# A change to a kernel

A Trainium2 kernel in Tile. Each change is traced through the code before it is run; then its result is given, and at the end why.

## The reference

~~~python
import numpy as np
import jax
import jax.numpy as jnp
def _softmax(x, axis=-1):
    return jax.nn.softmax(x, axis=axis)
def _gelu(x):
    return jax.nn.gelu(x, approximate=True)
def _silu(x):
    return jax.nn.silu(x)
def _sigmoid(x):
    return jax.nn.sigmoid(x)
def _layernorm(x, axis=-1, eps=1e-05):
    m = jnp.mean(x, axis=axis, keepdims=True)
    v = jnp.var(x, axis=axis, keepdims=True)
    return (x - m) / jnp.sqrt(v + eps)
def _scatter_add(tgt, idx, src, axis=0):
    return tgt.at[idx].add(src)
def _segment_sum(src, seg, n):
    return jax.ops.segment_sum(src, seg, n)
kernel_name = 'mk_gnn_resnorm_d1_gnn_r8_304728'
def setup_inputs(seed: int=0):
    np.random.seed(seed)
    _w = jnp.asarray
    def _rec_inputs():
        import jax
        import jax.numpy as jnp
        _gk = jax.random.key(seed)
        x = -0.000202 + 1 * jax.random.normal(jax.random.fold_in(_gk, 1), (12500, 64), jnp.float32)
        src = jax.random.randint(jax.random.fold_in(_gk, 2), (400000,), 0, 12500, jnp.int32)
        dst = jax.random.randint(jax.random.fold_in(_gk, 3), (400000,), 0, 12500, jnp.int32)
        _o = jnp.argsort(dst, stable=True)
        src = src[_o]
        dst = dst[_o]
        edge_attr_16 = 0.000196303 + 1.00016 * jax.random.normal(jax.random.fold_in(_gk, 11), (400000, 16), jnp.float32)
        return (x, src, dst, edge_attr_16)
    x, src, dst, edge_attr_16 = _rec_inputs()
    def _L0_gnn_setup():
        import jax, jax.numpy as jnp
        import numpy as np
        N_NODES = 12500
        N_EDGES = 200000
        HIDDEN = 64
        EDGE_DIM = 16
        key = jax.random.key(seed)
        ks = jax.random.split(key, 9)
        x = jax.random.normal(ks[0], (N_NODES, HIDDEN), dtype=jnp.float32)
        edge_index = jax.random.randint(ks[1], (2, N_EDGES), 0, N_NODES, dtype=jnp.int32)
        edge_attr = jax.random.normal(ks[2], (N_EDGES, EDGE_DIM), dtype=jnp.float32)
        s1 = 1.0 / np.sqrt(HIDDEN * 2 + EDGE_DIM)
        s2 = 1.0 / np.sqrt(HIDDEN)
        s3 = 1.0 / np.sqrt(HIDDEN * 2)
        W1 = jax.random.uniform(ks[3], (HIDDEN * 2 + EDGE_DIM, HIDDEN), jnp.float32, -s1, s1)
        b1 = jax.random.uniform(ks[4], (HIDDEN,), jnp.float32, -s1, s1)
        W2 = jax.random.uniform(ks[5], (HIDDEN, HIDDEN), jnp.float32, -s2, s2)
        b2 = jax.random.uniform(ks[6], (HIDDEN,), jnp.float32, -s2, s2)
        W3 = jax.random.uniform(ks[7], (HIDDEN * 2, HIDDEN), jnp.float32, -s3, s3)
        b3 = jax.random.uniform(ks[8], (HIDDEN,), jnp.float32, -s3, s3)
        return {'x': x, 'edge_index': edge_index, 'edge_attr': edge_attr, 'W1': W1, 'b1': b1, 'W2': W2, 'b2': b2, 'W3': W3, 'b3': b3}
    _L0_gnn_all = _L0_gnn_setup()
    _L0_gnn_in = {k: v for k, v in _L0_gnn_all.items() if k in ('W1', 'b1', 'W2', 'b2', 'W3', 'b3')}
    del _L0_gnn_all
    return {'x': x, 'src': src, 'dst': dst, 'edge_attr_16': edge_attr_16, 'L0_gnn_W1': _L0_gnn_in['W1'], 'L0_gnn_b1': _L0_gnn_in['b1'], 'L0_gnn_W2': _L0_gnn_in['W2'], 'L0_gnn_b2': _L0_gnn_in['b2'], 'L0_gnn_W3': _L0_gnn_in['W3'], 'L0_gnn_b3': _L0_gnn_in['b3']}
def reference(x, src, dst, edge_attr_16, L0_gnn_W1, L0_gnn_b1, L0_gnn_W2, L0_gnn_b2, L0_gnn_W3, L0_gnn_b3):
    import jax
    import jax.numpy as jnp
    def _L0_gnn_ref(x, edge_index, edge_attr, W1, b1, W2, b2, W3, b3):
        import jax, jax.numpy as jnp
        import numpy as np
        N_NODES = 12500
        N_EDGES = 200000
        HIDDEN = 64
        EDGE_DIM = 16
        src, dst = (edge_index[0], edge_index[1])
        m_in = jnp.concatenate([x[src], x[dst], edge_attr], axis=-1)
        h = jax.nn.silu(m_in @ W1 + b1)
        messages = jax.nn.silu(h @ W2 + b2)
        agg = jax.ops.segment_sum(messages, dst, num_segments=x.shape[0])
        node_in = jnp.concatenate([x, agg], axis=-1)
        return jax.nn.silu(node_in @ W3 + b3)
    edge_index = jnp.stack([src, dst])
    x = _layernorm(x + _L0_gnn_ref(x, edge_index, edge_attr_16, L0_gnn_W1, L0_gnn_b1, L0_gnn_W2, L0_gnn_b2, L0_gnn_W3, L0_gnn_b3), axis=-1)
    return x
_drawn_inputs = setup_inputs
def setup_inputs(seed=0):
    import zlib
    import numpy as np
    out = dict(_drawn_inputs(seed))
    spreads = {}
    factors = {}
    for name, (base, spread) in spreads.items():
        noise = np.random.default_rng([zlib.crc32(name.encode()), seed]).standard_normal(out[name].shape)
        drawn = base * np.exp(spread * noise) if base else spread * noise
        out[name] = jnp.asarray(drawn.astype(out[name].dtype))
    for name, factor in factors.items():
        out[name] = (out[name] * factor).astype(out[name].dtype)
    return out
~~~

## The kernel

This version passes the check below. Parts that the changes do not touch are left out, as marked.

~~~python
from contextlib import ExitStack
import concourse.bass as bass
import concourse.tile as tile
from concourse import mybir
from concourse.bass import ds
from concourse.masks import make_identity
from concourse._compat import with_exitstack
F32 = mybir.dt.float32
BF16 = mybir.dt.bfloat16
I32 = mybir.dt.int32
U8 = mybir.dt.uint8
U16 = mybir.dt.uint16
AF = mybir.ActivationFunctionType
OP = mybir.AluOpType
AX = mybir.AxisListType
PSUM = bass.MemoryType.PSUM
DRAM = bass.MemoryType.DRAM
ENG = mybir.EngineType
P = 128
G = 4
CT = 24
OT = 8
S = 48
SCT = 240
AHEAD = 3
SECOND = 2
# ... lines 27 to 33 stand in the diff
ACOLS = (36, 28)
VCOLS = (32, 0, 32, 32)
BASES = 16
PCOLS = 56
BATCH = 16
ROWS = (33, 2)
VRATE = (5, 2)
LOADS = (12, 32)
AADDR = 15744
TADDR = AADDR + 7360
PLANE = 25024
XADDR = TADDR + PLANE
X2ADDR = TADDR + 3 * PLANE
PHASE = 1536
OVER = 304
TURNS = tuple(range(51, 387, 48))
QUIET = 2
DRAIN = 8
LAG = CT * P // 32
AHEADS = 256
U = 125
NACC = 4
GAHEAD = 2
@with_exitstack
def kernel_body(
    ctx: ExitStack,
    tc: tile.TileContext,
# ... lines 61 to 67 stand in the diff
    src_pair: bass.AP,
    dst_c: bass.AP,
    dst_row: bass.AP,
    attr_t: bass.AP,
    attr_2: bass.AP,
    base: bass.AP,
    w1: bass.AP,
    b1: bass.AP,
    w2: bass.AP,
    b2: bass.AP,
    w3: bass.AP,
    b3: bass.AP,
    out: bass.AP,
    edges: int,
):
    nc = tc.nc
    N, D = x.shape
    const = ctx.enter_context(tc.tile_pool(name="const", bufs=1))
    dram = ctx.enter_context(tc.tile_pool(name="dram", bufs=1, space=DRAM))
    pa = dram.tile([N, D], F32, name="pa")
    badi = const.tile([1, 1], I32, name="badi")
    ident = const.tile([P, P], F32, name="ident")
    make_identity(nc, ident)
    identb = const.tile([P, P], BF16, name="identb")
    nc.vector.tensor_copy(identb, ident)
    twice = const.tile([P, 3, D], BF16, name="twice")
    nc.vector.memset(twice, 0.0)
    for s in range(2):
        h = slice(s * D, (s + 1) * D)
# ... lines 97 to 106 stand in the diff
    A = attr_t.shape[0]
    TILES = edges // P
    NO = base.shape[1]
    STEP = CT * P * N // edges
    assert 2 * (S + A) == P and N + S <= NP
    E = 2 * S
    const = ctx.enter_context(tc.tile_pool(name="fconst", bufs=1))
    fast = ctx.enter_context(tc.tile_pool(name="fast", bufs=1))
    scp = ctx.enter_context(tc.tile_pool(name="scp", bufs=2))
    srcs = {}
    def sources(k, part=None):
        n = min(SCT, TILES - k * SCT)
        if k not in srcs:
            srcs[k] = scp.tile([P, SCT], I32, name="sc")
        p = part or slice(0, n)
        nc.sync.dma_start(srcs[k][:, p], src_c[:, k * SCT + p.start:k * SCT + p.stop])
    sources(0, slice(0, CT))
    bib = fast.tile([33, NO], I32, name="bi")
    bi, bi8 = bib[0:1, :], bib[32:33, :]
    nc.sync.dma_start(bi, base)
    w1ab = const.tile([D, 2, D], F32, name="w1ab")
    nc.sync.dma_start(w1ab, w1[0:2 * D, :].rearrange("(s k) m -> k s m", k=D))
    dcp = ctx.enter_context(tc.tile_pool(name="dcp", bufs=2))
    dcs = {}
    def dests(k, part=None):
        n = min(SCT, TILES - k * SCT)
        if k not in dcs:
            dcs[k] = dcp.tile([P, SCT], I32, name="dc")
        p = part or slice(0, n)
        nc.sync.dma_start(dcs[k][:, p], dst_c[:, k * SCT + p.start:k * SCT + p.stop])
    dests(0, slice(0, CT))
    NA = PHASE + OVER
    agg = fast.tile([P, NA], F32, name="agg")
    left = agg[0:1, 0:2 * D].rearrange("o (s k) -> o s k", s=2)
    nc.scalar.dma_start(left[:, 0, :], b2.rearrange("(o k) -> o k", o=1))
    nc.scalar.dma_start(left[:, 1, :], b3.rearrange("(o k) -> o k", o=1))
    w1d = const.tile([P, P], F32, name="w1d")
    nc.vector.memset(w1d, 0.0)
    w2d = const.tile([P, P], F32, name="w2d")
    nc.vector.memset(w2d, 0.0)
    w3s = const.tile([P, D], F32, name="w3s")
    for s in range(2):
# ... lines 149 to 165 stand in the diff
    resident(0)
    for s in range(2):
        h = slice(s * D, (s + 1) * D)
        nc.scalar.dma_start(w2d[h, h], w2)
    resident(XC)
    w3x = const.tile([P, D], F32, name="w3x")
    nc.vector.memset(w3x, 0.0)
    b3r = const.tile([P, G, D], BF16, name="b3r")
    nc.vector.memset(b3r, 0.0)
    b2p = const.tile([3, 2, D], BF16, name="b2p")
    for s in range(3):
        part = agg[0:1, (2 + s) * D:(3 + s) * D].bitcast(BF16).rearrange("o (s k) -> o s k", s=2)
        nc.vector.tensor_copy(part, left)
        if s < 2:
            nc.vector.tensor_tensor(left, left, part, op=OP.subtract)
        nc.scalar.dma_start(b2p[s:s + 1], part)
    b2r = const.tile([P, OT, D], BF16, name="b2r")
    nc.vector.memset(b2r, 0.0)
    one3 = const.tile([P, P], BF16, name="one3")
    nc.vector.memset(one3, 0.0)
    nc.vector.memset(one3[:3], 1.0)
    ones = const.tile([1, P], F32, name="ones")
    nc.vector.memset(ones, 1.0)
    onec = const.tile([P, 1], F32, name="onec")
    nc.vector.memset(onec, 1.0)
    zero = const.tile([P, 1], F32, name="zero")
    nc.vector.memset(zero, 0.0)
    mis = ctx.enter_context(tc.tile_pool(name="mis", bufs=1, space=PSUM))
    def table(c):
        n = min(8 * P, N - c)
        ps = mis.tile([P, 8, D], F32, name="mm")
        k = (n + P - 1) // P
        for i in range(k):
            o = c + i * P
            m = min(P, NB - o)
            nc.tensor.matmul(ps[:m, i, :], stage[:D, o:o + m], w1ab[:, 0, :], start=True, stop=True)
        j = c // (8 * P) % RB
        t = v[:, 2 * j:2 * j + 2].rearrange("p a i d -> p (a i) d")
        f = n // P
        if f:
            nc.scalar.copy(t[:, :f], ps[:, :f])
            nc.scalar.dma_start(pa[c:c + f * P, :].rearrange("(i p) d -> p i d", p=P), t[:, :f])
        if n % P:
            nc.scalar.copy(t[:n % P, f], ps[:n % P, f])
            nc.scalar.dma_start(pa[c + f * P:c + n, :], t[:n % P, f, :])
# ... lines 211 to 213 left out
    nc.gpsimd.iota(rowi, pattern=[[1, S]], base=0, channel_multiplier=0)
    coli = fast.tile([P, 1], I32, name="coli")
    nc.gpsimd.iota(coli, pattern=[[0, 1]], base=0, channel_multiplier=1)
# ... lines 217 to 226 left out
    wps = ctx.enter_context(tc.tile_pool(name="wps", bufs=1, space=PSUM))
# ... lines 228 to 234 left out
    assert N - 1 - len(TURNS) * PHASE <= NA - S
    for k, (o, behind) in enumerate(zip(TURNS, TURNS[1:] + (NO,)), 1):
        assert o // (CT // OT) * STEP >= k * PHASE + LAG
        assert (o - 1) // (CT // OT) * STEP + AHEADS <= k * PHASE + OVER - S
# ... lines 239 to 241 left out
    def relative(k, a, b):
# ... lines 243 to 246 left out
        if f > a:
            nc.vector.tensor_tensor(rel[:, a:f].rearrange("p (c t) -> p c t", t=OT),
                                    dc[:, a:f].rearrange("p (c t) -> p c t", t=OT),
                                    wb[:, z + a // OT:z + f // OT, None].to_broadcast([P, (f - a) // OT, OT]), op=OP.subtract)
# ... lines 251 to 257 left out
    nc.vector.tensor_copy(w1bb[:D], w1ab[:, 1:2, :].to_broadcast([D, 2, D]))
    nc.sync.dma_start(w1bb[D + 1:, :, :], b1.rearrange("(o s k) -> o s k", o=1, s=1).to_broadcast([1, 2, D]))
# ... lines 260 to 264 left out
    xw = []
    for k in range(3):
        t = fast.tile([P, P], F32, name=f"xw{k}")
        nc.vector.memset(t, 0.0)
        for q in range(2):
            nc.sync.dma_start(t[E + q * A:E + (q + 1) * A, q * D:(q + 1) * D], w1[2 * D:2 * D + A, :])
        xw.append(t)
    octs = []
    for c in range(-(-TILES // CT)):
        t1 = min(TILES, (c + 1) * CT)
        octs += [(c, t, min(OT, t1 - t), t == c * CT, t + OT >= t1) for t in range(c * CT, t1, OT)]
    with tc.tile_pool(name="gat", bufs=AHEAD + 2) as gat, \
            tc.tile_pool(name="hot", bufs=2) as hot, \
            tc.tile_pool(name="ehp", bufs=THIRD + 3) as ehp, \
            tc.tile_pool(name="work", bufs=SECOND + 1) as work, \
            tc.tile_pool(name="msg", bufs=THIRD - SECOND + 1) as msg, \
            tc.tile_pool(name="ps1", bufs=2, space=PSUM) as ps1, \
            tc.tile_pool(name="ps2", bufs=1, space=PSUM) as ps2, \
            tc.tile_pool(name="psh", bufs=1, space=PSUM) as psh, \
            tc.tile_pool(name="psa", bufs=1, space=PSUM) as psa, \
            tc.tile_pool(name="px", bufs=1) as px, tc.tile_pool(name="pxi", bufs=1) as pxp, \
            tc.tile_pool(name="cx", bufs=6) as cx, tc.tile_pool(name="cxi", bufs=6) as cxi, \
            tc.tile_pool(name="rx", bufs=2) as rx, tc.tile_pool(name="rxi", bufs=2) as rxi, \
            tc.tile_pool(name="nx", bufs=2) as nx, tc.tile_pool(name="nv", bufs=1) as nv:
        got, loaded, made = {}, {}, {}
        tabb = tab.bitcast(U8)
        pxi = pxp.tile([65, 2 * P], I32, name="pxi")
        start = fast.tile([1, 8], F32, name="start")
        nc.vector.memset(start[:, 0:4], float(XADDR))
        nc.vector.memset(start[:, 4:8], float(X2ADDR))
        def shares(eng, o):
            if o < (ABEGIN if eng == ENG.Activation else VBEGIN):
                return (0, 0, 0, 0)
            if eng == ENG.Activation:
                return ACOLS
            n = (o + 1 - VBEGIN) * VRATE[0] // VRATE[1] - (o - VBEGIN) * VRATE[0] // VRATE[1]
            return VCOLS if n == 3 else VCOLS[:3] + (0,)
        def filled(o, b):
            return PCOLS * len(range(PICK + (b - PICK) % 2, o, 2))
        def whole(o):
            return min(filled(o, b) // P for b in range(2))
        counts = {}
        for eng in (ENG.Activation, ENG.DVE):
# ... lines 308 to 314 stand in the diff
            for o in range(len(octs) - QUIET - 2):
                if (whole(o) if eng == ENG.PE else counts[eng][o] // (2 * P)) > len(pairs[eng]):
                    pairs[eng].append(o + 2)
        slots = {o: [eng for eng in pairs if o in pairs[eng]] for o in range(len(octs))}
        cols, indices = {}, {}
        def picked(j, b):
            return banks[b][:, P + j % 2 * P:P + (j % 2 + 1) * P].rearrange("p (e s) -> p e s", s=2)
        def pick(o, part):
# ... lines 323 to 329 stand in the diff
                if j >= len(pairs[ENG.PE]):
                    return
                n = min(hi - c, P - e0, BATCH)
                _, regs = nc.values_load_multi_w_load_instructions(
# ... lines 334 to 341 stand in the diff
                c += n
        def place(o):
            j = whole(o)
            if whole(o + 1) == j or j >= len(pairs[ENG.PE]):
                return
            t = cols[ENG.PE, pairs[ENG.PE][j]] = px.tile([P, P], F32, name="px")
            for b in range(2):
                nc.vector.tensor_reduce(t[:, b * D:(b + 1) * D], picked(j, b), AX.X, OP.add)
        def columns(o, eng, part):
            lo = counts[eng][o] + sum(shares(eng, o)[:part])
            hi, most = lo + shares(eng, o)[part], LOADS[eng == ENG.DVE]
            while lo < hi:
                j, e0 = lo // (2 * P), lo % (2 * P)
                if j >= len(pairs[eng]):
                    return
                n = min(hi - lo, 2 * P - e0, most)
                key = eng, pairs[eng][j]
                if key not in cols:
                    cols[key] = cx.tile([P, P], F32, name="cx")
                t = cols[key].bitcast(U16)
                _, regs = nc.values_load_multi_w_load_instructions(
                    indices[eng, j][0:1, e0:e0 + n], engines=(eng,), min_val=XADDR,
                    max_val=X2ADDR + 2 * (N - 1), skip_runtime_bounds_check_because="src names a node")
                def word(i, p, h):
                    a = TADDR + h * PLANE
                    at = (regs[i] - a).with_bounds(min_val=0, max_val=2 * (N - 1), guaranteed_mod_val=0, out_of_modulus=2)
                    return tabb[p, h:h + 2, ds(at, 2)].bitcast(U16).rearrange("p h o -> p (h o)")
                for i in range(n):
                    e = e0 + i
                    k = e // 8 * 4 + e % 4
                    if eng == ENG.Activation:
                        p = slice(e % 8 // 4 * D, (e % 8 // 4 + 1) * D)
                        nc.scalar.activation(t[p, 2 * k:2 * k + 2], word(i, slice(0, D), 1), AF.Copy)
                    elif e % 8 < 4:
                        nc.vector.tensor_tensor(t[:, 2 * k:2 * k + 2], word(i, slice(0, P), 1), word(i + 4, slice(0, P), 3), op=OP.max)
                lo += n
        rpairs = []
        def rcount(o):
            return max(0, o - RAW) * ROWS[0] // ROWS[1]
        for o in range(RAW, len(octs) - 2):
            if rcount(o) >= 2 * P * (len(rpairs) + 1):
                rpairs.append(o + 1)
        single, rindex, rowreg = {}, {}, []
        pab = pa[:, :].bitcast(U8).rearrange("n d -> (n d)")
        def rows(o):
            for n in range(rcount(o), rcount(o + 1)):
# ... lines 388 to 393 left out
                if not rowreg:
                    _, rowreg[:] = nc.values_load_multi_w_load_instructions(
                        rindex[j][0:1, e:e + 32], engines=(ENG.SP,), min_val=0, max_val=4 * D * (N - 1),
# ... lines 397 to 402 left out
        def rload(o):
            yes, j = rbegun(o)
            if yes:
                rindex[j] = rxi.tile([1, 2 * P], I32, name="rxi")
                e = (octs[rpairs[j]][1] + 2 * len(slots[rpairs[j]])) * P
                nc.sync.dma_start(rindex[j], src_row[:, e:e + 2 * P])
# ... lines 409 to 420 left out
        def index(o):
            for eng, j in begun(o):
# ... lines 423 to 427 left out
                nc.sync.dma_start(t, src_pair[:, e:e + 2 * P])
                indices[eng, j] = t
        def address(o):
            for eng, j in begun(o):
# ... lines 432 to 436 left out
                nc.vector.scalar_tensor_tensor(t, t, 2.0, start[:, None, :].to_broadcast([1, P // 4, 8]), op0=OP.mult, op1=OP.add)
        winrow, winreg = {}, {}
        xt2b = xt2.bitcast(U8)
        banks = [psa.tile([P, 512], F32, name=f"pg{k}") for k in range(2)]
        def gather(o):
# ... lines 442 to 446 left out
            for i in range(n):
                if i // 2 < len(slots[o]) + (o in rpairs):
                    continue
                nc.gpsimd.indirect_dma_start(
                    out=ga[:, i, :], out_offset=None, in_=x if o < RAW else pa[:, :],
                    in_offset=bass.IndirectOffsetOnAxis(ap=sc[:, i:i + 1], axis=0))
            got[o] = ga
        def bases(eng, o):
            n = min(BASES if eng == ENG.SP else 4, NO - o)
            at, least, most = (bi8, 0, 8 * (N - 1)) if eng == ENG.SP else (bi, AADDR, AADDR + 4 * (NA - S))
# ... lines 457 to 474 left out
        def load(c, o0=0, o1=CT // OT):
            if c not in loaded:
                loaded[c] = hot.tile([P, CT // 2 * P], F32, name="oh")
            e = slice(o0 * OT // 2 * P, o1 * OT // 2 * P)
            d = slice(c * CT // 2 * P + e.start, c * CT // 2 * P + e.stop)
            nc.sync.dma_start(loaded[c][E:, e], attr_2[:, d])
        hots = {}
        def compare_nodes(o):
# ... lines 483 to 486 left out
            def compare(i, k, s, w):
                at = t0 + 2 * i + s
                nc.vector.tensor_tensor(eh[:, i:i + k, :, s:s + w], row[:, None, :, None].to_broadcast([P, k, S, w]),
                                        rel[:, at:at + k * w].rearrange("p (i s) -> p i s", s=w)[:, :, None, :].to_broadcast([P, k, S, w]),
# ... lines 491 to 497 left out
        def turn(o):
# ... lines 499 to 502 left out
            for i in range(k):
                nc.tensor.matmul(ph[:E, i, :], eh[:, i, :, 1], identb,
# ... lines 505 to 514 left out
        def first_layer(o):
# ... lines 516 to 521 left out
            if o < RAW:
# ... lines 523 to 527 left out
                for i in range(c, k):
                    nc.tensor.transpose(pt[:, i, :], ga[:, 2 * i:2 * i + 2, :].rearrange("p s d -> p (s d)"), ident)
                xg = msg.tile([P, OT // 2, P], F32, name="m")
                nc.vector.tensor_copy(xg[:, c:k], pt[:, c:k])
                nc.tensor.matmul(p1[:, c:k], w1d, xg[:, c:k], start=False, stop=True, skip_group_check=True)
            else:
                c = len(slots[o])
                for i in range(c, k):
                    g2 = single.pop(o) if o in rpairs and i == c else ga[:, 2 * i:2 * i + 2, :]
                    nc.tensor.matmul(p1[:, i, :], g2.rearrange("p s d -> p (s d)"), ident,
# ... lines 538 to 575 left out
        groups = [(c, min(G * P, N - c)) for c in range(0, N, G * P)]
        assert PHASE % (G * P) == 0 and N <= len(TURNS) * PHASE + NA
# ... lines 578 to 591 left out
        def node_begin(q, acc):
            p = groups[q][1] // G
            assert p * G == groups[q][1]
# ... lines 595 to 597 left out
        def node_slice(q, i, k):
# ... lines 599 to 601 left out
            nc.sync.dma_start(t[:D], xg[:, c + i * w:c + (i + 1) * w])
# ... lines 603 to 627 left out
        def root(q0, q1):
            a = slice(spot(q0), spot(q0) + (q1 - q0) * G)
            nc.scalar.activation(rstd[:, a], mv[:, a, 1], AF.Sqrt, bias=eps)
        def inverse(q0, q1):
            a = slice(spot(q0), spot(q0) + (q1 - q0) * G)
# ... lines 633 to 635 left out
            vi = v[:p, q % (2 * RB), i, :]
            j = spot(q) + i
            nc.vector.tensor_scalar(vi, vi, mv[:p, j, 0:1], rstd[:p, j:j + 1], op0=OP.subtract, op1=OP.mult)
        def store(q):
            c, n = groups[q]
            to, p = out[c:c + n, :].rearrange("(p i) d -> p i d", i=G), n // G
            for a, b in ((0, p // 16 * 16), (p // 16 * 16, p)):
                if b > a:
                    nc.sync.dma_start(to[a:b], v[a:b, q % (2 * RB)])
        due = [-(-(c + n + LAG) // STEP) for c, n in groups]
        NCH = octs[-1][0] + 1
        lead = {c: o for o, (c, t, n, first, last) in enumerate(octs) if first}
        todo = {}
        def later(o, f, *a):
            todo.setdefault(min(o, NO), []).append((f, a))
        early = sum(d < NCH for d in due)
        batches = [(q, min(q + RB, early - 1)) for q in range(0, early - 1, RB)]
        rest = early - 1
        for q in range(rest):
            o = lead[due[q]] + LAST - 1
            later(o - G, node_begin, q, acc)
            for i in range(G):
                later(o - G + i - 1, node_slice, q, i, 1)
                later(o - G + i, node_x, q, i)
                later(o + i, node_sums, q, i)
                later(o + G + 1 + i, node_stats, q, i)
            later(o - 1, node_load, q)
            later(o + G, node_silu, q)
            if groups[q][0] < len(TURNS) * PHASE:
                a = groups[q][0] % PHASE
                later(o + 2 * G, clear, max(a, OVER), a + G * P)
            todo[o + G + 1].insert(0, (node_add, (q,)))
        for q0, q1 in batches:
            o = lead[due[q1 - 1]] + LAST + 2 * G
            dense = q1 == rest
            later(o, root, q0, q1)
            later(o + 1, inverse, q0, q1)
            for r in range(q1 - q0):
                for i in range(G):
                    later(o + 1 + (r if dense else G * r + i), divide, q0 + r, i)
                later(o + 1 + (r if dense else G * r + G), store, q0 + r)
        RW = 8 * P
# ... lines 678 to 691 stand in the diff
                nc.vector.tensor_scalar(lag[:, k:k + 3 * S].rearrange("p (c t) -> p c t", t=3), rowi[:, :, None].to_broadcast([P, S, 3]),
                                        float(STEP), float(STEP * (k // 3)), op0=OP.mult, op1=OP.add)
            lag = lag[:, :NO]
            nc.vector.tensor_tensor(lag, lag, wb, op=OP.subtract)
            lim = nv.tile([P, 4], F32, name="lim")
            nc.vector.tensor_reduce(lim[:, 0:1], lims[:, 0, :], AX.X, OP.min)
            nc.vector.tensor_reduce(lim[:, 1:2], lims[:, 1, :], AX.X, OP.max)
            nc.vector.tensor_reduce(lim[:, 2:3], lag, AX.X, OP.max)
            nc.vector.tensor_reduce(lim[:, 3:4], lag, AX.X, OP.min)
            bad = nv.tile([P, 4], F32, name="bad")
            nc.vector.tensor_scalar(bad[:, 3:4], lim[:, 3:4], float(-AHEADS), None, op0=OP.is_lt)
            nc.vector.tensor_scalar(bad[:, 0:1], lim[:, 0:1], 0.0, None, op0=OP.is_lt)
            nc.vector.tensor_scalar(bad[:, 1:2], lim[:, 1:2], float(S - 1), None, op0=OP.is_gt)
            nc.vector.tensor_scalar(bad[:, 2:3], lim[:, 2:3], float(LAG), None, op0=OP.is_gt)
            return bad
        def verdict(bad):
            pc = ps2.tile([1, 4], F32, name="p2")
            nc.tensor.matmul(pc, onec, bad, start=True, stop=True)
            bs = nv.tile([1, 1], F32, name="bs")
            nc.vector.tensor_reduce(bs, pc, AX.X, OP.add)
            nc.vector.tensor_copy(badi, bs)
        def times(lags):
            at = {}
            for o in range(NO):
                at.setdefault(o + lags.get(NO - 1 - o, lags[None]), []).append(o)
            return at
        seconds = times({None: SECOND, **{k: 1 for k in range(DRAIN)}})
        adds = times({None: THIRD, **{k: 2 for k in range(DRAIN)}})
        folds = times({None: LAST, **{k: 3 for k in range(DRAIN)}})
        assert DRAIN >= 7 and CT // OT == 3
        for o in range(min(AHEAD, NO)):
            gather(o)
        window_load(0)
        load(0, 0, 1)
        load(0, 1, 3)
        window_load(1)
        window_load(2)
        relative(0, 0, CT)
        lims = nv.tile([P, 2, LP], F32, name="lims")
# ... lines 731 to 737 stand in the diff
            turn(0)
            turned(0)
            for c in range(0, 2 * 8 * P, 8 * P):
                table(c)
            window_product(0)
            window_copy(0)
            for o in range(NO + 2):
                if o == 0:
                    sources(0, slice(CT, SCT))
                    dests(0, slice(CT, SCT))
# ... lines 748 to 758 stand in the diff
                    nc.scalar.dma_start(w3x[:D], w3[0:D, :])
                    nc.vector.tensor_copy(b3r[:3], b2p[:, 1:2, :].to_broadcast([3, G, D]))
                if o == RAW:
                    nc.vector.memset(mv, 1.0)
                    nc.vector.memset(eps, 1e-5)
                    for k in range(2):
                        nc.vector.memset(nxs[k][D:], 0.0)
                index(o + 3)
                rload(o + 3)
                if o % (SCT // OT) == 6 and (o // (SCT // OT) + 1) * SCT < TILES:
                    sources(o // (SCT // OT) + 1)
                ahead = o // (SCT // OT) + 1
                phase = o % (SCT // OT) if ahead * SCT < TILES else None
                if phase == 14:
                    dests(ahead)
                if o + AHEAD < NO:
                    gather(o + AHEAD)
                if o + 3 < NO and octs[o + 3][3]:
                    load(octs[o + 3][0])
                if o + 3 < NO:
                    window_load(o + 3)
                if o + 1 < NO:
                    turn(o + 1)
                if o + 1 < NO - 1:
                    window_product(o + 1)
                for b in range(0, NO, 4):
                    if o == b + (4 if b < NO - DRAIN else 2):
                        bases(ENG.DVE, b)
                for q in folds.get(o, []) if o != NO else []:
                    add_window(q)
                place(o - 1)
                if o == 1:
# ... lines 791 to 797 stand in the diff
                    for q in adds.get(o, []):
                        add_up(q)
                    for q in seconds.get(o, []):
                        second_layer(q)
                if o == NO - 1:
                    assert NG == rest + 2 and groups[rest][0] + groups[rest][1] + LAG <= (NO - 4) // (CT // OT) * STEP
                    behind()
                    for q in folds[NO]:
                        add_window(q)
                    bad = limits()
                if o < NO:
                    first_layer(o)
                pick(o, 0)
                for f, a in todo.get(o, []) if o < NO else []:
                    if f is node_silu:
                        f(*a)
                if o == 0:
                    nc.vector.tensor_copy(b2r[:3], b2p[:, 0:1, :].to_broadcast([3, OT, D]))
                if o + 1 < NO:
                    if o + 1 < NO - 1:
                        window_copy(o + 1)
                    if o + 1 == NO - 2:
                        window_product(o + 2)
                        window_copy(o + 2)
                    columns(o, ENG.DVE, 1)
                    turned(o + 1)
                    columns(o, ENG.DVE, 2)
                columns(o, ENG.DVE, 3)
                if phase == 20:
                    relative(ahead, 0, min(SCT, TILES - ahead * SCT))
                for i in range(2):
                    if phase == 22 + 2 * i:
                        limit(ahead, i)
                    if o == 10 + 2 * i:
                        limit(0, i)
                if o >= 1:
                    for c in tables[(o - 1) * per:o * per]:
                        table(c)
                if o != NO - 1:
                    behind()
                    pick(o, 1)
                if o == NO:
                    for i in range(G):
# ... lines 841 to 873 left out
            assert NO not in todo
# ... lines 875 to 885 left out
            for q in range(rest, NG):
                for i in range(G):
                    divide(q, i)
                if q == NG - 1:
                    flag = nc.values_load(badi[0:1, 0:1], min_val=0, max_val=4 * P,
                                          skip_runtime_bounds_check_because="a count of partitions")
                store(q)
    return flag
@with_exitstack
def general(ctx, tc, ident, x, xt, src_c, dst_c, dst_row, attr_t, w1, b1, w2, b2, w3, b3, out, edges):
    nc = tc.nc
    N, D = x.shape
    A = attr_t.shape[0]
    turns = edges // (U * P)
    assert turns * U * P == edges
    ROWS = N + P
    dram = ctx.enter_context(tc.tile_pool(name="gdram", bufs=1, space=DRAM))
    const = ctx.enter_context(tc.tile_pool(name="gconst", bufs=1))
    pa = dram.tile([N, D], F32, name="gpa")
    pb = dram.tile([N, D], F32, name="gpb")
    accs = [dram.tile([ROWS, D], F32, name=f"acc{k}") for k in range(NACC)]
    w1ab = const.tile([D, 2, D], F32, name="gw1ab")
    nc.sync.dma_start(w1ab, w1[0:2 * D, :].rearrange("(s k) m -> k s m", k=D))
    w1c = const.tile([A, D], F32, name="w1c")
    nc.sync.dma_start(w1c, w1[2 * D:2 * D + A, :])
    b1c = const.tile([D, 1], F32, name="b1c")
    nc.sync.dma_start(b1c, b1.rearrange("(k o) -> k o", o=1))
    w2b = const.tile([D + 1, D], F32, name="w2b")
    nc.sync.dma_start(w2b[0:D, :], w2)
    nc.sync.dma_start(w2b[D:D + 1, :], b2.rearrange("(o k) -> o k", o=1))
    w3x = const.tile([D, D], F32, name="gw3x")
    nc.sync.dma_start(w3x, w3[0:D, :])
    w3b = const.tile([D + 1, D], F32, name="w3b")
    nc.sync.dma_start(w3b[0:D, :], w3[D:2 * D, :])
    nc.sync.dma_start(w3b[D:D + 1, :], b3.rearrange("(o k) -> o k", o=1))
    before = const.tile([P, P], F32, name="before")
    col = const.tile([P, P], I32, name="col")
    nc.gpsimd.iota(col, pattern=[[1, P]], base=0, channel_multiplier=-1)
    nc.vector.tensor_scalar(before, col, 0.0, None, op0=OP.is_lt)
    spare = const.tile([P, 1], F32, name="spare")
    sparei = const.tile([P, 1], I32, name="sparei")
    nc.gpsimd.iota(sparei, pattern=[[0, 1]], base=N, channel_multiplier=1)
# ... lines 928 to 933 left out
    node_groups = [(c, min(G * P, N - c)) for c in range(0, N, G * P)]
    def tiles(c, n):
        return [(i, min(P, n - i * P)) for i in range((n + P - 1) // P)]
    with tc.tile_pool(name="gpre", bufs=3) as pre, tc.tile_pool(name="zero", bufs=1) as zp, \
            tc.tile_pool(name="gpre_ps", bufs=4, space=PSUM) as pps:
        width = ROWS * D // P
        assert width * P == ROWS * D
        zero = zp.tile([P, width], F32, name="zero")
        nc.gpsimd.memset(zero, 0.0)
        for a in accs:
            nc.scalar.dma_start(bass.AP(tensor=a.tensor, offset=a.offset, ap=[[width, P], [1, width]]), zero)
        for c, n in node_groups:
            xc = pre.tile([D, G * P], F32, name="gxc")
            nc.sync.dma_start(xc[:, :n], xt[:, c:c + n])
            ps = pps.tile([P, G, 2 * D], F32, name="gps")
            t = pre.tile([P, G, 2 * D], F32, name="gt")
            for i, p in tiles(c, n):
# ... lines 951 to 953 left out
                r = slice(c + i * P, c + i * P + p)
                nc.sync.dma_start(pa[r, :], t[:p, i, :D])
                nc.sync.dma_start(pb[r, :], t[:p, i, D:])
    groups = [(t, min(G, U - t)) for t in range(0, U, G)]
    with tc.tile_pool(name="turn", bufs=1) as turn, tc.tile_pool(name="ggat", bufs=GAHEAD + 2) as gat, \
# ... lines 959 to 962 left out
        with tc.For_i(0, turns, 1) as it:
            si = turn.tile([P, U], I32, name="si")
            nc.sync.dma_start(si, src_c[:, ds(it * U, U)])
            di = turn.tile([P, U], I32, name="di")
            nc.sync.dma_start(di, dst_c[:, ds(it * U, U)])
# ... lines 968 to 972 left out
            def gather(g):
# ... lines 974 to 976 left out
                for i in range(n):
                    for o, table, ix in ((ga, pa, si), (gb, pb, di)):
                        nc.gpsimd.indirect_dma_start(
                            out=o[:, i, :], out_offset=None, in_=table[:, :],
                            in_offset=bass.IndirectOffsetOnAxis(ap=ix[:, t0 + i:t0 + i + 1], axis=0))
                at = gat.tile([A, G * P], F32, name="at")
                e = it * (U * P) + t0 * P
                nc.sync.dma_start(at[:, :n * P], attr_t[:, ds(e, n * P)])
                dr = gat.tile([P, G * P], I32, name="gdr")
                nc.sync.dma_start(dr[:, :n * P], dst_row[:, ds(e, n * P)].to_broadcast([P, n * P]))
                got[g] = ga, gb, at, dr
            def compute(g):
# ... lines 989 to 992 left out
                nc.vector.tensor_tensor(same[:, :n], dr.rearrange("p (g e) -> p g e", g=G)[:, :n],
                                        df[:, t0:t0 + n, None].to_broadcast([P, n, P]), op=OP.is_equal)
                earlier = work.tile([P, G, P], F32, name="earlier")
                nc.vector.tensor_tensor(earlier[:, :n], same[:, :n],
                                        before[:, None, :].to_broadcast([P, n, P]), op=OP.mult)
# ... lines 998 to 1006 left out
                for i in range(n):
                    c = slice(i * P, (i + 1) * P)
                    nc.tensor.matmul(p1[:, c], ga[:, i, :], ident, start=False, stop=False, skip_group_check=True)
                    nc.tensor.matmul(p1[:, c], gb[:, i, :], ident, start=False, stop=(i == n - 1),
# ... lines 1011 to 1024 left out
            def scatter(g):
                t0, n = groups[g]
                s, ix = done.pop(g)
                for i in range(n):
                    nc.gpsimd.indirect_dma_start(
                        out=accs[(t0 + i) % NACC][:, :],
                        out_offset=bass.IndirectOffsetOnAxis(ap=ix[:, i:i + 1], axis=0),
# ... lines 1032 to 1041 left out
    with tc.tile_pool(name="ld", bufs=3) as ld, tc.tile_pool(name="nw", bufs=3) as nw, \
# ... lines 1043 to 1048 left out
        for k, (c, n) in enumerate(node_groups):
            xc = ld.tile([D, G * P], F32, name="gxn")
            nc.sync.dma_start(xc[:, :n], xt[:, c:c + n])
# ... lines 1052 to 1054 left out
            for i, p in tiles(c, n):
                r = slice(c + i * P, c + i * P + p)
                parts = []
                for q in range(NACC):
                    a = ld.tile([P, D], F32, name=f"a{q}")
                    nc.sync.dma_start(a[:p], accs[q][r, :])
                    parts.append(a)
                for q in range(1, NACC):
                    nc.vector.tensor_add(parts[0][:p], parts[0][:p], parts[q][:p])
                e = slice(i * P, i * P + p)
                nc.tensor.transpose(pt[:, e], parts[0][:p, :], ident[:p, :p])
                nc.scalar.copy(h[0:D, e], pt[:, e])
                nc.tensor.matmul(po[:p, i, :], xc[:, e], w3x, start=True, stop=False)
                nc.tensor.matmul(po[:p, i, :], h[:, e], w3b, start=False, stop=True)
                z = nw.tile([P, D], F32, name="gz")
                nc.scalar.activation(z[:p], po[:p, i], AF.Silu)
                nc.scalar.dma_start(v[:p, k, i, :], x[r, :])
                nc.vector.tensor_add(v[:p, k, i, :], v[:p, k, i, :], z[:p])
                st = nw.tile([P, 6], F32, name="gst")
                nc.vector.bn_stats(st[:p], v[:p, k, i, :])
                nc.vector.bn_aggr(mv[:p, k * G + i, :], st[:p])
        rstd = const.tile([P, NG * G], F32, name="grstd")
        eps = const.tile([P, 1], F32, name="geps")
        nc.vector.memset(eps, 1e-5)
        nc.scalar.activation(rstd, mv[:, :, 1], AF.Sqrt, bias=eps)
        nc.vector.reciprocal(rstd, rstd)
        for k, (c, n) in enumerate(node_groups):
            for i, p in tiles(c, n):
                j = k * G + i
                nc.vector.tensor_scalar(v[:p, k, i, :], v[:p, k, i, :], mv[:p, j, 0:1], rstd[:p, j:j + 1],
                                        op0=OP.subtract, op1=OP.mult)
                nc.sync.dma_start(out[c + i * P:c + i * P + p, :], v[:p, k, i, :])
def kernel(x, src, dst, edge_attr_16, L0_gnn_W1, L0_gnn_b1, L0_gnn_W2, L0_gnn_b2, L0_gnn_W3, L0_gnn_b3):
    import numpy as np
    import concourse.bacc as bacc
    from concourse.bass_utils import run_bass_kernel_spmd
    x = np.ascontiguousarray(x)
    n, d = x.shape
    e, a = edge_attr_16.shape
    tiles = e // P
    assert tiles * P == e
    pad = (tiles % 2) * P
    dst = np.asarray(dst)
    chunks = -(-tiles // CT)
    more = chunks * CT * P - e
    attr_2 = np.concatenate([np.asarray(edge_attr_16), np.zeros((more, a), x.dtype)])
    attr_2 = attr_2.reshape(-1, 2, P, a).transpose(1, 3, 0, 2).reshape(2 * a, -1)
    arrays = {
# ... lines 1103 to 1109 stand in the diff
        "src_pair": np.concatenate([np.asarray(src), np.zeros(pad, np.asarray(src).dtype)]).reshape(-1, 2, P // 4, 4).transpose(0, 2, 1, 3).reshape(1, -1),
        "dst_c": dst.reshape(tiles, P).T,
        "dst_row": np.concatenate([dst, np.full(pad, -1, dst.dtype)])[None],
        "attr_t": np.concatenate([np.asarray(edge_attr_16), np.zeros((pad, a), x.dtype)]).T,
        "attr_2": attr_2,
        "base": dst[::OT * P][None],
        "w1": L0_gnn_W1, "b1": L0_gnn_b1, "w2": L0_gnn_W2, "b2": L0_gnn_b2, "w3": L0_gnn_W3, "b3": L0_gnn_b3,
    }
    arrays = {f"in_{k}": np.ascontiguousarray(v) for k, v in arrays.items()}
    nc = bacc.Bacc("TRN2", target_bir_lowering=False, num_devices=1, dynamic_dma_scratch_size=8192)
    args = [nc.dram_tensor(k, v.shape, mybir.dt.from_np(v.dtype), kind="ExternalInput").ap() for k, v in arrays.items()]
    args.append(nc.dram_tensor("out_0", (n, d), F32, kind="ExternalOutput").ap())
    with tile.TileContext(nc) as tc:
        kernel_body(tc, *args, e)
    r = run_bass_kernel_spmd(nc, [arrays], core_ids=[0])
    return r.results[0]["out_0"]
~~~

## The check

Each version is built for the chip and then run in the instruction-level simulator with its race detector on. The run must end, and the outputs must be finite and agree with the reference within bounds. A version can fail by a data race, a semaphore race, a deadlock, NaN or inf, wrong values, a read of memory that it has not written, or a refusal by the build. The simulator fills memory that was never written with NaN and refuses most reads of bytes that still belong to an earlier tile. Tile gives a tile its slot at its first write; tiles of one tag take their slots in the order in which the code first writes them, while other ready work may be reordered; a deadlock over slots is found when the kernel is built. The race detector takes semaphore waits and drains, with what follows from them, as order. Queue order serves between TensorE's matmuls and transposes, except in the row-tile case below; on another engine it does not order a compute instruction's write after an earlier compute instruction's read, whatever the distance. It also counts as data races, when nothing orders them, two engines on one PSUM bank and 32-partition quadrant, reads included; two matmuls from different row tiles of one tiling mode into one bank and quadrant; and two Pool instructions in which different Q7 cores both read or both write the same 16 partitions, the cores being counted from each operand's start partition. A wait on an engine's compute instruction covers its earlier compute instructions. Most reads of SBUF or PSUM bytes last written under another tensor's name are refused, padding included.

## Change 1, to the kernel above

~~~diff
--- before.py
+++ after.py
@@ -27,7 +27,7 @@
 THIRD = 4
 LAST = 5
 RAW = 11
-ABEGIN = 4
+ABEGIN = 8
 VBEGIN = 9
 PICK = 10
 TABLES = 7
@@ -61,7 +61,6 @@
     x: bass.AP,
     xt: bass.AP,
     xt2: bass.AP,
-    xhl: bass.AP,
     xg: bass.AP,
     src_c: bass.AP,
     src_row: bass.AP,
@@ -97,10 +96,10 @@
         nc.vector.tensor_copy(twice[h, 1, :], identb[h, h])
     twice = twice.rearrange("p s d -> p (s d)")
     with ExitStack() as inner:
-        flag = windows(inner, tc, ident, identb, twice, badi, pa, x, xt, xt2, xhl, xg, src_c, src_row, src_pair, dst_c, dst_row, attr_t, attr_2, base, w1, b1, w2, b2, w3, b3, out, edges)
+        flag = windows(inner, tc, ident, identb, twice, badi, pa, x, xt, xt2, xg, src_c, src_row, src_pair, dst_c, dst_row, attr_t, attr_2, base, w1, b1, w2, b2, w3, b3, out, edges)
     with tc.If(flag > 0):
         general(tc, ident, x, xt, src_c, dst_c, dst_row, attr_t, w1, b1, w2, b2, w3, b3, out, edges)
-def windows(ctx, tc, ident, identb, twice, badi, pa, x, xt, xt2, xhl, xg, src_c, src_row, src_pair, dst_c, dst_row, attr_t, attr_2, base, w1, b1, w2, b2, w3, b3, out, edges):
+def windows(ctx, tc, ident, identb, twice, badi, pa, x, xt, xt2, xg, src_c, src_row, src_pair, dst_c, dst_row, attr_t, attr_2, base, w1, b1, w2, b2, w3, b3, out, edges):
     nc = tc.nc
     N, D = x.shape
     NP = xt.shape[1]
@@ -149,17 +148,21 @@
         h = slice(s * D, (s + 1) * D)
         nc.scalar.dma_start(w1d[h, h], w1[0:D, :])
     XC = 2048
-    NB = xhl.shape[2]
+    NB = -(-N // 16) * 16
     assert 2 * NB == PLANE and NB % 16 == 0
     tab = fast.tile([P, 5, NB], BF16, name="tab")
     stage = tab[:, 3:5, :].rearrange("p h n -> p (h n)").bitcast(F32)
     bottom = tab[:, 1:3, :].rearrange("p h n -> p (h n)").bitcast(F32)
-    def resident2(c):
-        w = min(XC, NB - c)
-        nc.scalar.dma_start(tab[D:, 3:5, c:c + w].bitcast(U16), xhl[:, :, c:c + w])
-    def resident1(c):
-        w = min(XC, NB - c)
-        nc.scalar.dma_start(tab[:D, 1:3, c:c + w].bitcast(U16), xhl[:, :, c:c + w])
+    halves = tab[:, 3:5, :].rearrange("p h n -> p (h n)").rearrange("p (n s) -> p s n", s=2)
+    def split(c):
+        for a in (slice(c, min(c + XC // 2, NB)), slice(c + XC // 2, min(c + XC, NB))):
+            if a.start < a.stop:
+                nc.scalar.activation(tab[:D, 1:3, a].bitcast(U16), halves[:D, :, a].bitcast(U16), AF.Copy)
+    def second(c):
+        a = slice(c, min(c + XC, NB))
+        nc.sync.dma_start(tab[D:, 3:5, a], tab[:D, 1:3, a])
+    def cleared(t, c):
+        nc.sync.dma_start(t[:, c:min(c + XC, NB)], bottom[D:, :min(XC, NB - c)])
     def resident(c):
         w = min(XC, NB - c)
         nc.scalar.dma_start(stage[:D, c:c + w], xt[:, c:c + w])
@@ -308,7 +311,7 @@
             counts[eng] = [0]
             for o in range(len(octs) + 8):
                 counts[eng].append(counts[eng][-1] + sum(shares(eng, o)))
-        assert all(k % 8 == 0 for k in VCOLS) and all(k % 4 == 0 for k in ACOLS + (PCOLS // 2,) + LOADS)
+        assert all(k % 8 == 0 for k in VCOLS) and all(k % 4 == 0 for k in ACOLS + LOADS) and PCOLS % 8 == 0
         pairs = {}
         for eng in (ENG.Activation, ENG.DVE, ENG.PE):
             pairs[eng] = []
@@ -323,7 +326,7 @@
             if o < PICK:
                 return
             c, hi, b = filled(o, o % 2), filled(o + 1, o % 2), o % 2
-            middle = c + PCOLS // 2
+            middle = c + PCOLS // 16 * 8
             c, hi = (c, middle) if part == 0 else (middle, hi)
             while c < hi:
                 j, e0 = c // P, c % P
@@ -334,8 +337,8 @@
                     indices[ENG.PE, j][0:1, b * P + e0:b * P + e0 + n], engines=(ENG.PE,), min_val=TADDR,
                     max_val=TADDR + 2 * (N - 1), skip_runtime_bounds_check_because="src names a node")
                 g = picked(j, b)
-                for i in range(n):
-                    s, k = (e0 + i) % 8 // 4, (e0 + i) // 8 * 4 + i % 4
+                for i in (8 * a + 4 * s + q for a in range(n // 8) for q in range(4) for s in range(2)):
+                    s, k = i % 8 // 4, (e0 + i) // 8 * 4 + i % 4
                     at = (regs[i] - TADDR).with_bounds(min_val=0, max_val=2 * (N - 1), guaranteed_mod_val=0, out_of_modulus=2)
                     nc.tensor.matmul(g[:, k, :], twice[:, (1 - s) * D:(3 - s) * D], tabb[:, 0:3:2, ds(at, 2)].bitcast(BF16),
                                      start=(s == 0), stop=(s == 1), skip_group_check=True)
@@ -678,14 +681,13 @@
         def remainders(k):
             parts = [slice(c, min(c + RW, NB)) for c in (2 * k * RW, (2 * k + 1) * RW) if c < NB]
             for a in parts:
-                high = tab[:D, 3:5, :].rearrange("p h n -> p (h n)").rearrange("p (n s) -> p n s", s=2)[:, a, 1]
+                high = halves[:D, 1, a]
                 nc.vector.tensor_tensor(stage[:D, a], stage[:D, a], high, op=OP.subtract)
             for a in parts:
                 nc.vector.tensor_copy(tab[:D, 0, a], stage[:D, a])
             for a in parts:
                 nc.vector.tensor_tensor(tab[D:, 0, a], stage[:D, a], tab[:D, 0, a], op=OP.subtract)
-            for a in parts:
-                nc.vector.memset(stage[:D, a], 0.0)
+            cleared(stage[:D], 2 * k * RW)
         def limits():
             lag = tab[:, 0, :].bitcast(F32)[:, :-(-NO // (3 * S)) * 3 * S]
             for k in range(0, NO, 3 * S):
@@ -731,7 +733,6 @@
         tables = list(range(2 * 8 * P, N, 8 * P))
         per = -(-len(tables) // TABLES)
         parts = list(range(0, NB, XC))
-        loads = [(resident, c) for c in parts[2:]] + [(resident1, c) for c in parts] + [(resident2, c) for c in parts]
         with tc.manual_schedule(engines={ENG.PE, ENG.Activation, ENG.DVE, ENG.SP}):
             compare_nodes(0)
             compare_nodes(1)
@@ -748,11 +749,16 @@
                 for k in range(0, NA, XC)[3 * o - 3:3 * o] if o else []:
                     n = min(XC, NA - k)
                     nc.scalar.activation(agg[:, k:k + n], zero.to_broadcast([P, n]), AF.Copy)
-                for f, c in loads[5 * o:5 * o + 5]:
-                    f(c)
-                for c in parts[3 * o - 3:3 * o] if 1 <= o < 4 else []:
-                    w = min(XC, NB - c)
-                    nc.scalar.activation(bottom[D:, c:c + w], zero[D:].to_broadcast([D, w]), AF.Copy)
+                if o == 0:
+                    for c in parts[2:]:
+                        resident(c)
+                    nc.scalar.activation(bottom[D:, :XC], zero[D:].to_broadcast([D, XC]), AF.Copy)
+                for c in parts[o:o + 1]:
+                    split(c)
+                for c in parts[o - 1:o] if o else []:
+                    second(c)
+                    if o > 1:
+                        cleared(bottom[D:], c)
                 if o == 3:
                     for s in range(2):
                         nc.scalar.dma_start(w3s[s * D:(s + 1) * D, :], w3[D:2 * D, :])
@@ -791,7 +797,7 @@
                     relative(0, CT, SCT)
                 if o + 2 < NO:
                     compare_nodes(o + 2)
-                if 1 <= o < VBEGIN:
+                if 1 <= o <= len(parts):
                     remainders(o - 1)
                 columns(o, ENG.DVE, 0)
                 def behind():
@@ -1103,7 +1109,6 @@
         "x": x,
         "xt": np.concatenate([x, np.zeros((P, d), x.dtype)]).T,
         "xt2": np.repeat(np.pad(x, ((0, P), (0, 1))).T, 2, axis=1),
-        "xhl": np.pad(x, ((0, -n % 16), (0, 0))).view(np.uint16).reshape(-1, d, 2).transpose(1, 2, 0),
         "xg": np.concatenate([x[c:c + G * P].T.reshape(d, -1, G).transpose(0, 2, 1).reshape(d, -1) for c in range(0, n, G * P)], axis=1),
         "src_c": np.asarray(src).reshape(tiles, P).T,
         "src_row": np.asarray(src)[None],
~~~

### Trace

1. The hunks in order.
- `ABEGIN` 4 to 8: the first ScalarE `columns` moves later.
- `xhl` leaves the signatures, the call and the host arrays.
- `NB` is computed; `resident1/2` give way to `halves`, `split`, `second`, `cleared`, all on the tile `tab` (planes 0 to 4).
- The assert on `PCOLS` changes; `middle` becomes `c + PCOLS // 16 * 8`; the matmul order in `pick` changes (PSUM `banks`).
- `remainders`: `high` comes from `halves`; the VectorE memset becomes a `cleared` DMA on the SP queue.
- Main loop: `loads` is removed; `resident`, `split`, `second`, `cleared` are rescheduled; `remainders` runs for `1 <= o <= len(parts)`.

2. Sizes. N = 12500, so NB = 782·16 = 12512 and 2·NB = 25024 = `PLANE`. `parts` = 0, 2048, ..., 12288, seven entries; the last is 224 wide. `stage` is planes 3 and 4 seen as 12512 fp32: column n occupies bf16 elements 2n, 2n+1 of the joined planes. So `halves[:, 0, n]` is the low half and `halves[:, 1, n]` the high half, the order of the old `xhl` view. `high = halves[:D, 1, a]` names the same elements as the old expression. No allocation changes size.

3. Is `split` legal and exact? It is a ScalarE Copy from `halves[:D, :, a]` (uint16, steps 1 and 2) to `tab[:D, 1:3, a]`, both [64, 2, 1024] in SBUF, partitions from dim 0, starts 2-byte aligned. The Trainium skill, "ScalarE: Activation LUTs", gives the internal compute as fp32, which holds every integer up to 65535 exactly. Plane 1 gets low halves, plane 2 high halves, as `resident1` wrote. For c = 12288 the first slice is 12288:12512, the second has start 13312 > stop 12512 and is skipped.

4. Does `split` read `stage` before `remainders` alters it? `split(parts[o])` is written in trip o, and `remainders(o - 1)` with RW = 1024 covers columns 2048(o−1) to 2048·o. So `split(0)` is in trip 0 and `remainders(0)` in trip 1; `split(12288)` is in trip 6 and `remainders(6)` in trip 7. Each read is traced before the overwrite, on one tile, so Tile records the write-after-read edge. The writers `resident(0)`, `resident(XC)` precede the loop, and `parts[2:]` are written at `o == 0`, before any `split` of them.

5. Does `remainders` still follow `table`? `tables` = 2048, ..., 12288 in steps of 1024, eleven entries, `per` = ⌈11/7⌉ = 2. Trip o runs `tables[2(o−1):2o]`, columns 2048·o to 2048(o+1); these are altered by `remainders(o)` in trip o+1. Trip 6 runs table 12288, trip 7 runs `remainders(6)`. The old range 1..8 had an empty `remainders(7)` (c = 14336 > NB), so 1..7 loses nothing.

6. `second(c)` copies `tab[:D, 1:3, a]` to `tab[D:, 3:5, a]` in trip o for `parts[o - 1]`, one trip after `split` wrote it. Trips 1 to 7 cover all seven parts. Both sides are bf16, so there is no cast on the SP queue. The destination lies on partitions 64 to 127, while `stage[:D]` uses 0 to 63; the bytes are disjoint.

7. Is `bottom[D:]` fully zeroed? `bottom[D:, :XC]` is written at `o == 0` from `zero[D:]`. `cleared(bottom[D:], c)` runs for o = 2..7 with c = 2048..12288, reading `bottom[D:, :min(XC, NB - c)]`. Source columns 0:2048 and destination from 2048 on do not overlap; the last copies 224 columns. All 12512 columns are covered by trip 7. The source was written under `tab`'s own name and is never rewritten in the printed lines.

8. `cleared(stage[:D], 2 * k * RW)`: 2·RW = 2048 = XC, so the DMA covers exactly both `parts` of `remainders(k)`; for k = 6 it is 12288:12512. It follows the VectorE reads of `stage[:D, a]` and is a tracked write-after-read on `tab`. Its first use is trip 1, after the zeros of trip 0. The removed memsets carried no waits that others need: the readers of these zeros now depend on the DMA itself.

9. Who reads the tables first? ScalarE `word(i, slice(0, D), 1)` reads planes 1, 2 on partitions 0 to 63, complete after trip 6; `ABEGIN` = 8. VectorE from `VBEGIN` = 9 reads planes 1, 2 and 3, 4 on all partitions: top data with bottom zeros (trip 7), top zeros (trip 7) with bottom data (trip 7). `pick` from `PICK` = 10 reads planes 0 and 2: plane 0 from `remainders` (trip 7). Every writer precedes its reader in trace order. These reads carry register offsets. ScalarE's entries in `counts` and `pairs`, and with them its places in `slots`, are derived from `shares`, so the later start shifts them together; the index loaders in lines 409 to 436 are partly left out.

10. Could the fixed schedule deadlock? Under `manual_schedule` each listed engine's queue waits in written order. In trip 1, SP's `second(0)` waits on ScalarE's `split(0)` of trip 0, and `cleared(stage[:D], 0)` waits on VectorE instructions written just before it. All waits point to instructions traced earlier, and no pool tag is added, so no cycle forms.

11. `pick` batches. PCOLS = 56, so `filled` is a multiple of 56 and `middle` = c + 24. With c = 0: part 0 gives n = 16, 8; part 1 (24 to 56) gives 16, 16. With c = 112: part 0 spans 112 to 136, n = min(24, 16, 16) = 16, then e0 = 0, n = 8. All of c, e0, n are multiples of 8, so `n // 8` drops nothing and `i % 8 // 4` equals the old `(e0 + i) % 8 // 4`. The asserts hold: 36, 28, 12, 32 divide by 4; 56 by 8.

12. `pick` accumulation. The order of i is 0, 4, 1, 5, 2, 6, 3, 7, 8, 12, ...; i = 0 has s = 0, k = e0/2, and i = 4 has s = 1 with the same k. Each `start=True` matmul is followed at once by its partner into `g[:, k, :]`. The Trainium skill, "PSUM — Partial Sum Buffer", states that a first matmul clears the written-bits of the whole bank, and warns that a second first matmul breaks an open group. Here no other start falls between the two. The s = 0 matmul sets the bits of its two columns, and s = 1 adds: `twice` columns 64:192 for s = 0, 0:128 for s = 1, so each edge lands in its own output half and zeros are added to the other. Earlier columns keep their data when bits clear. No group now spans part 0 and part 1. Other writers of `banks` are in lines left out.

13. Weighing. Steps 2 to 12 show no fault: every byte of `tab` read later has a writer traced earlier, the ranges tile 12512 columns exactly, and the new matmul order keeps each group closed. The riskiest new access is the SP DMA `cleared(stage[:D], 2 * k * RW)`, overwriting bytes that ScalarE and VectorE read; it is closed by its place as the last line of `remainders`, one trip after `for c in parts[o:o + 1]: split(c)`. The forecast is a pass.

Verdict before the run: it passes the check (chance of passing: 80 in 100).

### Result

The version produced NaN or inf.

~~~text
NonfiniteError: tab_103 has 510 nan elements, 0.194549560546875%
~~~

## Trying a fix

The message counts 510 NaNs in `tab_103`; 510 over 0.19454956% gives 262144 elements, which is 64 · 2 · 2048, the full-width source `tab[:D, 1:3, a]` of `second(c)`. Plane 1 there holds the low 16 bits of fp32 words. `second` names them by the tile's own type, BF16. Near-random bits have an all-ones exponent once in 256, so 131072 low halves give about 512 such patterns, nearly all NaN. The bytes are right; the type is wrong. The change set this off: the removed `resident1` and `resident2` wrote through `bitcast(U16)`, as `split` still does, and step 6 weighed only the absence of a cast. Both sides of the DMA need U16. `cleared` moves fp32 zeros, and `word` already reads U16, so neither shares the slip.

~~~diff
--- before.py
+++ after.py
@@ -161,5 +161,5 @@
     def second(c):
         a = slice(c, min(c + XC, NB))
-        nc.sync.dma_start(tab[D:, 3:5, a], tab[:D, 1:3, a])
+        nc.sync.dma_start(tab[D:, 3:5, a].bitcast(U16), tab[:D, 1:3, a].bitcast(U16))
     def cleared(t, c):
         nc.sync.dma_start(t[:, c:min(c + XC, NB)], bottom[D:, :min(XC, NB - c)])
~~~

As uint16 the raw halves have no NaN, and the DMA moves the same bytes between the same partitions, with equal types on both sides and thus no cast. Shapes, queue, order and space stay as they were. The remaining risk is a second fault that the early stop hid, such as a race around `cleared` or the new order in `pick`; the trace gives no sign of one, so a pass is likely. Chance of passing: 86 in 100.

The patched version passed the check.

The run confirms that typing both sides of the `second` DMA as U16 removes the refusal, and no second fault appeared; it was not run on a chip. The patch moves the same bytes in the same order, so it quiets the check rather than altering the program, and gives up nothing of the change. "step 6 weighed only the absence of a cast" is false: step 6 also weighed coverage and disjoint bytes.

## Why change 1 failed

The deciding rule follows from the message and the passing run: the simulator refuses NaN patterns in most operands that are read as float, even in a plain copy. Before the change, `resident1` and `resident2` moved the raw halves as integers. The Trainium skill, "DMA: Bandwidth & Descriptors", describes an ordinary DMA as a memory copy, and with bf16 on both sides here there is no cast, so only the checker objects.

The trace in hindsight. Step 6 visited the faulty line and closed it with "Both sides are bf16, so there is no cast on the SP queue." That is true, but the step did not ask what the raw low halves are when they are viewed as bf16. Step 3 had already recorded "Plane 1 gets low halves", and step 9 had named `word` as their reader; `split` and `word` both carry `.bitcast(U16)`, and `second` did not. Step 13 then named `cleared(stage[:D], 2 * k * RW)` as the riskiest access; that line copies zeros and stands unchanged in the patched version. Its sentence that "Steps 2 to 12 show no fault" is false, because the line of step 6 is at fault under the check, and its forecast of a pass is false with it. The coverage in step 8 holds.

To carry over. When a change adds a copy or DMA over a float-typed tile that holds raw bits, such as halves of wider words, check the dtype under which the new operand is viewed: low halves of fp32 read as bf16 can include NaN patterns, which the simulator refuses. Compare with the `.bitcast` on the accesses that the change replaces.
